# A change to a kernel

A Trainium2 kernel in raw Bass. Each change is traced through the code before it is run; then its result is given, and at the end why.

## The inputs

From the reference program:

~~~python
kernel_name = 'mk_adj_preln_d4_adj_r2_39b4b2'
~~~

The reference program's inputs, by name, type and shape:

~~~text
x: float32 [2048, 256]
adj: float32 [2048, 2048]
L0_gnn_Wks: float32 [8, 256, 64]
L0_gnn_Wqs: float32 [8, 256, 64]
L0_gnn_Wvs: float32 [8, 256, 64]
L0_gnn_Wo: float32 [8, 64, 256]
L1_gnn_W: float32 [256, 256]
L1_gnn_b: float32 [256]
L2_gnn_W1: float32 [128, 256]
L2_gnn_b1: float32 [128]
L2_gnn_W2: float32 [256, 128]
L2_gnn_b2: float32 [256]
L3_gnn_W_node: float32 [256, 256]
L3_gnn_b_node: float32 [256]
L3_gnn_K: float32 [4, 256, 256]
L3_gnn_A_self: float32 [4, 256]
L3_gnn_A_neigh: float32 [4, 256]
~~~

## The kernel

This version passes the check below. Parts that the changes do not touch are left out, as marked.

~~~python
from contextlib import ExitStack
import concourse.bass as bass
from concourse import mybir
F32 = mybir.dt.float32
F32R = mybir.dt.float32r
BF16 = mybir.dt.bfloat16
U8 = mybir.dt.uint8
ALU = mybir.AluOpType
ACT = mybir.ActivationFunctionType
AX = mybir.AxisListType
P = 128
N = 2048
D = 256
HEADS = 8
HD = 64
PAIRS = HEADS // 2
TILES = N // P
DC = D // P
BANK = 512
QUARTERS = N // BANK
CHUNKS = HEADS * QUARTERS
GAT_HEADS = 4
DX = D + GAT_HEADS
# ... lines 24 to 29 left out
HUGE = 3.0e38
def ds(i, size):
    return bass.ds(i * size, size)
def wait(eng, sem, value):
    if isinstance(value, int) and value <= 0:
        return
    eng.wait_ge(sem, value)
def wait_apart(eng, sem, value, passed):
    wait(eng, sem, value)
    if not isinstance(value, int):
        eng.sem_inc(passed, 1)
def stack_queries(eng, q_hi, q_lo, q_stack, p, stacked):
    for half in range(2):
        src = slice(half * HD, (half + 1) * HD)
# ... lines 44 to 48 left out
def project_keys_values(nc, x, adj, q_hi, q_lo, q_stack, k_stack, v, w, ident, eps, mv, rstd, row_sum,
                        col_count, dram):
    with ExitStack() as ctx:
        def sb(name, shape, dt=F32):
            return ctx.enter_context(nc.sbuf_tensor(name, shape, dt))
        def sem(name):
            return ctx.enter_context(nc.semaphore(name))
# ... lines 56 to 60 left out
        xc = sb("a_xc", [P, 2, D])
        hT = sb("a_hT", [P, 2, DC, BANK])
        turn_ps = [ctx.enter_context(nc.psum_tensor(f"a_turn{i}", [P, BANK], F32)) for i in range(2)]
# ... lines 64 to 144 left out
                def statistics(t):
                    if t % TPC == 0:
                        dve.wait_ge(x_loaded[t // TPC], 16)
                    nc.vector.bn_stats(stats[:, t, :], x[:, t, :]).then_inc(ln_step, 1)
                    dve.wait_ge(ln_step, t + 1)
                    nc.vector.bn_aggr(mv[:, t, :], stats[:, t, :]).then_inc(stats_ready, 1)
# ... lines 151 to 190 left out
                def deviation(t):
                    act.wait_ge(stats_ready, t + 1)
                    nc.scalar.activation(std[:, t:t + 1], mv[:, t, 1:2], ACT.Sqrt, bias=eps[:, :])\
                        .then_inc(std_ready, 1)
# ... lines 195 to 227 left out
                def turn(t):
                    pe.wait_ge(centred, t + 1)
                    wait(pe, relu_done, t - 1)
                    for d in range(DC):
                        last = nc.tensor.transpose(turn_ps[t % 2][:, d * P:(d + 1) * P],
                                                   xc[:, t % 2, d * P:(d + 1) * P], ident["i"][:, :])
                    last.then_inc(turned, 1)
# ... lines 235 to 265 left out
def build_mask(nc, dve, adj, own, ident, mask_step, done):
    nc.vector.tensor_scalar(adj, adj, -MASK_VAL, MASK_VAL, ALU.mult, ALU.add).then_inc(mask_step, 1)
    dve.wait_ge(mask_step, done + 1)
    nc.vector.tensor_tensor(own, own, ident["not"][:, :], ALU.mult).then_inc(mask_step, 1)
# ... lines 270 to 276 stand in the diff
        def sem(name):
            return ctx.enter_context(nc.semaphore(name))
        def ps(name):
            return ctx.enter_context(nc.psum_tensor(name, [P, BANK], F32))
        probs = sb("probs", [P, 4, N])
        probs_T = sb("probs_T", [P, 2, 2, BANK])
        xc = sb("b_xc", [P, D])
# ... lines 284 to 293 left out
        T = [ps(f"turn{i}") for i in range(2)]
        O = [ps(f"heads{i}") for i in range(2)]
        M = ps("misc")
        adj_loaded = sem("adj_loaded")
# ... lines 298 to 303 stand in the diff
        x_turned = sem("b_x_turned")
        relu_done = sem("b_relu_done")
# ... lines 306 to 310 left out
        scores_read = sem("scores_read")
# ... lines 312 to 332 left out
        with nc.Block() as block:
            @block.sync
            def _(sp):
                adj_rows = dram["adj"].rearrange("(t p) n -> t p n", p=P)
                def body(t, s, has_prev, has_cur, has_next):
                    if has_next:
                        wait_apart(sp, scores_read, CHUNKS * t, sp_passed)
                        sp.dma_start(mask[:, 1 - s, :], adj_rows[ds(t + 1, 1), :, :].rearrange("a p n -> (a p) n"))\
                            .then_inc(adj_loaded, 16)
                        for p in range(PAIRS):
                            wait_apart(sp, q_split, t + 1, sp_passed)
# ... lines 344 to 349 stand in the diff
                    if has_next:
                        pool.wait_ge(adj_loaded, 16 * (t + 1))
                        wait(pool, counted, t)
                        nc.gpsimd.tensor_tensor(col_count[:, :], mask[:, 1 - s, :], col_count[:, :], ALU.add)\
# ... lines 354 to 357 left out
            def _(dve):
# ... lines 359 to 369 left out
                def mask_scores(t, s, pair, j):
                    half, c = divmod(j, QUARTERS)
# ... lines 372 to 479 left out
            def _(pe):
# ... lines 481 to 533 left out
                def body(t, s, has_prev, has_cur, has_next):
                    for pair in range(PAIRS):
# ... lines 536 to 538 left out
                        for k in range(QUARTERS):
# ... lines 540 to 566 left out
                            if k == 0 and pair == 2 and has_next:
                                wait(pe, x_added, t)
                                pe.wait_ge(inv_copied, g - 1)
                                turn_x(t + 1)
                            if k == 2 and pair == 2 and has_next:
# ... lines 572 to 578 stand in the diff
        def sem(name):
# ... lines 580 to 586 stand in the diff
        xc = sb("c_xc", [P, 2, D])
        hT = sb("c_hT", [P, 2, DC, P])
        y = sb("y", [P, 2, DX])
        yr = sb("yr", [P, D])
        stats = sb("c_stats", [P, 6])
        mv = sb("c_mv", [P, 2, 2])
# ... lines 593 to 602 stand in the diff
        ones_b = sb("ones_b", [P, 1], BF16)
        in_deg_inv = sb("in_deg_inv", [P, TILES])
        r = sb("r", [P, TILES])
        r_any = sb("r_any", [P, TILES])
        scores = sb("gat_scores", [P, TILES, GAT_HEADS])
# ... lines 608 to 610 left out
        y_sum = sb("y_sum", [P, D])
        all_sum_T = sb("all_sum_T", [P, DC, P])
        all_k = sb("all_k", [P, GAT_HEADS, D])
        u = sb("u", [P, 2, D])
        acc = sb("acc", [P, 2, D])
        w2a = sb("w2a", [P, D])
        w2b = sb("w2b", [P, DC, P])
        w2b_T = sb("w2b_T", [P, D])
# ... lines 619 to 625 stand in the diff
        sum_ps = [ps("sum0"), ps("sum1")]
# ... lines 627 to 633 stand in the diff
        prep_pool = sem("prep_pool")
        prep_dve = sem("prep_dve")
        prep_pe = sem("prep_pe")
        prep_act = sem("prep_act")
        ln_step = sem("c_ln_step")
# ... lines 639 to 641 left out
        deg_ready = sem("deg_ready")
        deg_root = sem("deg_root")
        x_step = sem("x_step")
# ... lines 645 to 647 left out
        dense_ready = sem("dense_ready")
        y_step = sem("y_step")
# ... lines 650 to 657 stand in the diff
        gat_exp = sem("gat_exp")
        z_ready = sem("z_ready")
        z_step = sem("z_step")
# ... lines 661 to 668 stand in the diff
            return ap.rearrange("p a d -> p (a d)")
        def over_ticks(eng, tick, first=2, lead=0):
            def peeled(t):
                tick(t, t % 2, lambda lag: 0 <= t - lag < TILES)
            for t in range(first):
                peeled(t)
            with eng.Fori(first // 2, TILES // 2 - lead) as i:
                for s in range(2):
                    tick(2 * i + s, s, lambda lag: True)
            for t in range(TILES - 2 * lead, TILES + 2):
                peeled(t)
        with nc.Block() as block:
            @block.sync
            def _(sp):
# ... lines 683 to 717 stand in the diff
                    sp.dma_start(out_rows[ds(t, 1), :, :].rearrange("a p d -> (a p) d"), acc[:, s, :])\
                        .then_inc(out_stored[s], 16)
                with sp.Fori(0, TILES // 2) as i:
                    for s in range(2):
                        store(2 * i + s, s)
                for s in range(2):
                    wait_apart(sp, out_stored[s], 16 * TILES // 2, sp_passed)
            @block.gpsimd
            def _(pool):
                nc.gpsimd.memset(ones[:, :], 1.0).then_inc(prep_pool, 1)
# ... lines 728 to 733 stand in the diff
                    nc.gpsimd.tensor_tensor(y_sum[:, :], y[:, s, 0:D], y_sum[:, :], ALU.add)\
                        .then_inc(y_summed, 1)
# ... lines 736 to 741 left out
            def _(dve):
                def statistics(n, t, s):
                    nc.vector.bn_stats(stats[:, :], one(x[:, ds(t, 1), :])).then_inc(ln_step, 1)
                    wait_apart(dve, ln_step, n + 1, dve_passed)
                    nc.vector.bn_aggr(mv[:, s, :], stats[:, :]).then_inc(stats_ready, 1)
                def center(n, t, s):
                    own = one(x[:, ds(t, 1), :])
                    dve.wait_ge(std_ready, n + 1)
                    nc.vector.reciprocal(rstd[:, s:s + 1], std[:, s:s + 1]).then_inc(rstd_ready, 1)
                    dve.wait_ge(rstd_ready, n + 1)
                    wait(dve, x_turned, n - 1)
                    nc.vector.tensor_scalar(xc[:, s, :], own, mv[:, s, 0:1], rstd[:, s:s + 1],
                                            ALU.subtract, ALU.mult).then_inc(centred, 1)
                def finish_y(layer, t, s):
                    n = (layer - 1) * TILES + t
                    width = DX if layer == 3 else D
# ... lines 758 to 765 stand in the diff
                            .then_inc(y_step, 1)
                        full = yr[:, :]
                    elif layer == 3:
                        nc.vector.tensor_copy(one(scores[:, ds(t, 1), :]), y[:, s, D:DX]).then_inc(y_step, 1)
# ... lines 770 to 773 left out
                    dve.wait_ge(y_step, YS * n + 2)
                    to = parts[layer % 2]
                    hi = to[:, ds(t, 1), 0, :].rearrange("p a d -> p (a d)")
                    lo = to[:, ds(t, 1), 1, :].rearrange("p a d -> p (a d)")
                    nc.vector.tensor_copy(hi, full).then_inc(y_step, 1)
# ... lines 779 to 829 stand in the diff
                        if live(0):
                            scale = in_deg_inv if layer == 1 else r
                            own = one(x[:, ds(t, 1), :])
                            dve.wait_ge(sums_ready, n + 1)
                            nc.vector.scalar_tensor_tensor(out=own, in0=sum_ps[s][:, 0:D], scalar=scale[:, ds(t, 1)],
                                                           in1=own, op0=ALU.mult, op1=ALU.add).then_inc(x_step, 1)
# ... lines 836 to 875 left out
                def out_tick(t, s, live):
                    if live(0):
                        n = 2 * TILES + t
                        dve.wait_ge(sums_ready, n + 1)
                        wait(dve, x_turned, n + TILES - 1)
                        nc.vector.tensor_copy(u[:, s, :], sum_ps[s][:, 0:D]).then_inc(x_step, 1)
# ... lines 882 to 887 stand in the diff
                        if isinstance(o, int):
                            wait(dve, out_stored[s], 16 * (o // 2))
# ... lines 890 to 892 left out
                        for h in range(GAT_HEADS):
                            src = all_k[:, h, :]
# ... lines 895 to 913 left out
            def _(act):
# ... lines 915 to 923 left out
                def deviation(n, s):
                    act.wait_ge(stats_ready, n + 1)
                    nc.scalar.activation(std[:, s:s + 1], mv[:, s, 1:2], ACT.Sqrt, bias=eps[:, :])\
                        .then_inc(std_ready, 1)
                def widen(n, t, s):
# ... lines 929 to 989 stand in the diff
                    pe.wait_ge(centred, n + 1) if src is xc else pe.wait_ge(x_step, XS * (n - TILES) + 2)
                    wait(pe, h_ready, n)
                    for d in range(DC):
                        last = nc.tensor.transpose(turn_ps[0][:, d * P:(d + 1) * P],
                                                   src[:, s, d * P:(d + 1) * P], ident["i"][:, :])
                    last.then_inc(x_turned, 1)
                def dense(layer, n, s):
                    pe.wait_ge(h_ready, n + 1)
                    wait(pe, y_step, YS * (n - 2) + 1)
                    weights, width = ((w1, D), (w2, D), (w3, DX))[layer - 1]
                    for d in range(DC):
# ... lines 1001 to 1106 stand in the diff
                        o = t - 2
                        pe.wait_ge(h_ready, n - 2 + TILES + 1)
                        wait(pe, z_step, 2 * GAT_HEADS * (o - 1))
# ... lines 1110 to 1116 left out
def build(nc, dram, out):
    with ExitStack() as ctx:
        def sb(name, shape, dt=F32):
            return ctx.enter_context(nc.sbuf_tensor(name, shape, dt))
        x = sb("x", [P, TILES, D])
        ident = {name: sb("ident_" + name, [P, P]) for name in ("i", "not", "bias")}
# ... lines 1123 to 1128 stand in the diff
            w = {"q": heads.enter_context(nc.sbuf_tensor("wq", [P, DC, HEADS * HD], F32)),
# ... lines 1130 to 1143 stand in the diff
def kernel(**inputs):
    import numpy as _np
# ... lines 1146 to 1149 left out
    arrays, dram = {}, {}
    for name in _INS:
        a = _np.ascontiguousarray(inputs[name])
        arrays[f"in_{name}_dram"] = a
        dram[name] = nc.dram_tensor(f"in_{name}_dram", a.shape, _mybir.dt.from_np(a.dtype),
# ... lines 1155 to 1159 left out
~~~

## The check

Each version is built for the chip and then run in the instruction-level simulator with its race detector on. The run must end, and the outputs must be finite and agree with the reference within bounds. A version can fail by a data race, a semaphore race, a deadlock, NaN or inf, wrong values, a read of memory that it has not written, or a refusal by the build. The simulator fills memory that was never written with NaN and refuses most reads of bytes that still belong to an earlier tile.

## Change 1, to the kernel above

~~~diff
--- before.py
+++ after.py
@@ -270,7 +270,8 @@
     dve.wait_ge(mask_step, done + 2)
     nc.vector.tensor_tensor(own, own, ident["bias"][:, :], ALU.add).then_inc(mask_step, 1)
     dve.wait_ge(mask_step, done + 3)
-def attend(nc, x, mask, q_hi, q_lo, q_stack, k_stack, v, w, ident, mv, rstd, row_sum, col_count, dram):
+def attend(nc, x, mask, q_hi, q_lo, q_stack, k_stack, v, w, ident, mv, rstd, row_sum, col_count,
+           w1, bias1, dram):
     with ExitStack() as ctx:
         def sb(name, shape, dt=F32):
             return ctx.enter_context(nc.sbuf_tensor(name, shape, dt))
@@ -298,6 +299,7 @@
         sp_passed = sem("b_sp_passed")
         dve_passed = sem("b_dve_passed")
         mask_step = sem("mask_step")
+        next_loaded = sem("next_loaded")
         counted = sem("counted")
         rows_summed = sem("rows_summed")
         centred = sem("b_centred")
@@ -344,6 +346,14 @@
                             wait_apart(sp, scores_ready, CHUNKS * t + 2 * QUARTERS * (p + 1), sp_passed)
                             stack_queries(sp, q_hi, q_lo, q_stack, p, q_stacked[p])
                 over_tiles(sp, body)
+                sp.dma_start(w1[:, :, :], dram["L1_gnn_W"].rearrange("(c p) o -> p c o", p=P))\
+                    .then_inc(next_loaded, 16)
+                sp.dma_start(bias1[:, :], dram["L1_gnn_b"].rearrange("(a n) -> a n", a=1).broadcast_to([P, D]))\
+                    .then_inc(next_loaded, 16)
+                for n in range(2):
+                    sp.wait_ge(scores_read, CHUNKS * (TILES - 1 + n))
+                    sp.dma_start(mask[:, n, :], adj_rows[n, :, :]).then_inc(next_loaded, 16)
+                sp.wait_ge(next_loaded, 16 * 4)
             @block.gpsimd
             def _(pool):
                 def body(t, s, has_prev, has_cur, has_next):
@@ -572,7 +582,7 @@
                                 pe.wait_ge(inv_copied, g)
                                 project_queries(t + 1)
                 over_tiles(pe, body)
-def graph_layers(nc, x, ident, eps, row_sum, col_count, dram, out):
+def graph_layers(nc, x, adj, ident, eps, row_sum, col_count, w1, bias1, dram, out):
     with ExitStack() as ctx:
         def sb(name, shape, dt=F32):
             return ctx.enter_context(nc.sbuf_tensor(name, shape, dt))
@@ -580,7 +590,6 @@
             return ctx.enter_context(nc.semaphore(name))
         def ps(name):
             return ctx.enter_context(nc.psum_tensor(name, [P, BANK], F32))
-        adj = sb("adj_in", [P, 2, N])
         adj_T = sb("adj_T", [P, TILES, N], U8)
         block_T = sb("block_T", [P, 2, N], F32R)
         parts = [sb(f"parts{i}", [P, TILES, 2, D], F32R) for i in range(2)]
@@ -593,10 +602,9 @@
         std = sb("c_std", [P, 2])
         rstd = sb("c_rstd", [P, 2])
         deg1 = sb("deg1", [P, TILES])
-        w1 = sb("w1", [P, DC, D])
         w2 = sb("w2", [P, DC, D])
         w3 = sb("w3", [P, DC, DX])
-        bias = sb("bias", [P, 3, DX])
+        bias = sb("bias", [P, 2, DX])
         gat_k = sb("gat_k", [P, DC, GAT_HEADS, D])
         ones = sb("ones", [P, P])
         ident_r = sb("ident_r", [P, P], F32R)
@@ -619,7 +627,7 @@
         wn_T = sb("wn_T", [P, DC, D])
         a_bc = sb("a_bc", [P, 2, GAT_HEADS, D])
         va = sb("va", [P, DC, GAT_HEADS])
-        va_junk = sb("va_junk", [P, D])
+        k_a = [all_k[:, :, :], a_bc[:, 1, :, :]]
         b_col = sb("b_col", [P, 1 + DC])
         b_bc = sb("b_bc", [P, 1 + DC, P])
         turn_ps = [ps("c_turn0"), ps("c_turn1")]
@@ -627,7 +635,9 @@
         small_ps = ps("small")
         dense_ps = [ps("dense0"), ps("dense1")]
         z_ps = [[dense_ps[0], dense_ps[1]], [turn_ps[1], ps("z3")]]
-        loaded = sem("weights_loaded")
+        adj_banks = [sum_ps[0], sum_ps[1], turn_ps[1], z_ps[1][1]]
+        w2_loaded = sem("w2_loaded")
+        w3_loaded = sem("w3_loaded")
         sp_passed = sem("c_sp_passed")
         dve_passed = sem("c_dve_passed")
         adj_in = [sem("adj_in0"), sem("adj_in1")]
@@ -650,8 +660,7 @@
         y_split = sem("y_split")
         y_summed = sem("y_summed")
         adj_turned = sem("adj_turned")
-        adj_kept_even = sem("adj_kept_even")
-        adj_kept_odd = sem("adj_kept_odd")
+        adj_kept = sem("adj_kept")
         block_ready = sem("block_ready")
         sums_ready = sem("sums_ready")
         gat_step = sem("gat_step")
@@ -661,8 +670,8 @@
         out_ready = sem("tile_out_ready")
         out_stored = [sem("out_stored0"), sem("out_stored1")]
         QB = BANK // P
-        LOADS = 14
-        VECTORS = 3 + 1 + DC * GAT_HEADS + 1 + DC
+        W2_LOADS = 5
+        W3_LOADS = 2 * DC + 3
         YS = 3
         XS = 2
         def one(ap):
@@ -683,35 +692,36 @@
                 adj_rows = dram["adj"].rearrange("(t p) n -> t p n", p=P)
                 def flat_bc(ap, n):
                     return ap.rearrange("(a n) -> a n", a=1).broadcast_to([P, n])
-                def load_adj(t, s):
-                    sp.dma_start(adj[:, s, :], adj_rows[ds(t, 1), :, :].rearrange("a p n -> (a p) n"))\
-                        .then_inc(adj_in[s], 16)
-                sp.dma_start(w1[:, :, :], dram["L1_gnn_W"].rearrange("(c p) o -> p c o", p=P)).then_inc(loaded, 16)
-                sp.dma_start(bias[:, 0, 0:D], flat_bc(dram["L1_gnn_b"], D)).then_inc(loaded, 16)
-                load_adj(0, 0)
-                load_adj(1, 1)
-                sp.dma_start(w2a[:, :], dram["L2_gnn_W1"]).then_inc(loaded, 16)
-                sp.dma_start(w2b[:, :, :], dram["L2_gnn_W2"].rearrange("(c p) m -> p c m", p=P)).then_inc(loaded, 16)
-                sp.dma_start(bias[:, 1, 0:D], flat_bc(dram["L2_gnn_b2"], D)).then_inc(loaded, 16)
-                sp.dma_start(w3[:, :, 0:D], dram["L3_gnn_W_node"].rearrange("(c p) o -> p c o", p=P)).then_inc(loaded, 16)
-                sp.dma_start(bias[:, 2, 0:D], flat_bc(dram["L3_gnn_b_node"], D)).then_inc(loaded, 16)
+                def next_adj(t, s):
+                    for half in range(2):
+                        cols = slice(half * N // 2, (half + 1) * N // 2)
+                        wait_apart(sp, adj_turned, QUARTERS * (t - 2) + 2 * (half + 1), sp_passed)
+                        sp.dma_start(adj[:, s, cols], adj_rows[ds(t, 1), :, cols].rearrange("a p n -> (a p) n"))\
+                            .then_inc(adj_in[s], 16)
+                sp.dma_start(w2b[:, :, :], dram["L2_gnn_W2"].rearrange("(c p) m -> p c m", p=P))\
+                    .then_inc(w2_loaded, 16)
+                sp.dma_start(w2a[:, :], dram["L2_gnn_W1"]).then_inc(w2_loaded, 16)
+                sp.dma_start(b_col[:, 0:1], dram["L2_gnn_b1"].rearrange("(p a) -> p a", a=1)).then_inc(w2_loaded, 16)
+                sp.dma_start(bias[:, 0, 0:D], flat_bc(dram["L2_gnn_b2"], D)).then_inc(w2_loaded, 16)
+                sp.dma_start(w3[:, :, 0:D], dram["L3_gnn_W_node"].rearrange("(c p) o -> p c o", p=P))\
+                    .then_inc(w2_loaded, 16)
+                next_adj(2, 0)
                 for c in range(DC):
                     sp.dma_start(gat_k[:, c, :, :],
                                  dram["L3_gnn_K"][:, c * P:(c + 1) * P, :].rearrange("h p f -> p h f"))\
-                        .then_inc(loaded, 16)
+                        .then_inc(w3_loaded, 16)
+                next_adj(3, 1)
                 for i, name in enumerate(("L3_gnn_A_self", "L3_gnn_A_neigh")):
                     sp.dma_start(a_bc[:, i, :, :].rearrange("p h f -> p (h f)"),
-                                 flat_bc(dram[name].rearrange("h f -> (h f)"), GAT_HEADS * D)).then_inc(loaded, 16)
-                sp.dma_start(b_col[:, 0:1], dram["L2_gnn_b1"].rearrange("(p a) -> p a", a=1)).then_inc(loaded, 16)
+                                 flat_bc(dram[name].rearrange("h f -> (h f)"), GAT_HEADS * D)).then_inc(w3_loaded, 16)
                 for c in range(DC):
                     sp.dma_start(b_col[:, 1 + c:2 + c],
                                  dram["L3_gnn_b_node"][c * P:(c + 1) * P].rearrange("(p a) -> p a", a=1))\
-                        .then_inc(loaded, 16)
-                with sp.Fori(1, TILES // 2) as i:
+                        .then_inc(w3_loaded, 16)
+                sp.dma_start(bias[:, 1, 0:D], flat_bc(dram["L3_gnn_b_node"], D)).then_inc(w3_loaded, 16)
+                with sp.Fori(2, TILES // 2) as i:
                     for s in range(2):
-                        t = 2 * i + s
-                        wait_apart(sp, adj_turned, QUARTERS * (t - 1), sp_passed)
-                        load_adj(t, s)
+                        next_adj(2 * i + s, s)
                 out_rows = out.rearrange("(t p) d -> t p d", p=P)
                 def store(t, s):
                     wait_apart(sp, out_ready, t + 1, sp_passed)
@@ -728,6 +738,21 @@
                 nc.gpsimd.memset(ones_b[:, :], 1.0).then_inc(prep_pool, 1)
                 nc.gpsimd.memset(y_sum[:, :], 0.0).then_inc(prep_pool, 1)
                 pool.wait_ge(prep_pool, 3)
+                pool.wait_ge(w2_loaded, 16 * W2_LOADS)
+                nc.gpsimd.tensor_tensor(b_bc[:, 0, :], ones[:, :], b_col[:, 0:1].to_broadcast([P, P]), ALU.mult)\
+                    .then_inc(prep_pool, 1)
+                pool.wait_ge(w3_loaded, 16 * W3_LOADS)
+                nc.gpsimd.tensor_tensor(a_bc[:, 0, :, :], a_bc[:, 0, :, :], a_bc[:, 1, :, :], ALU.add)\
+                    .then_inc(prep_pool, 1)
+                pool.wait_ge(prep_pool, 5)
+                for c in range(DC):
+                    nc.gpsimd.tensor_tensor(k_a[c], gat_k[:, c, :, :], a_bc[:, 0, :, :], ALU.mult)\
+                        .then_inc(prep_pool, 1)
+                for c in range(DC):
+                    nc.gpsimd.tensor_tensor(b_bc[:, 1 + c, :], ones[:, :],
+                                            b_col[:, 1 + c:2 + c].to_broadcast([P, P]), ALU.mult)\
+                        .then_inc(prep_pool, 1)
+                pool.wait_ge(prep_pool, 5 + 2 * DC)
                 def add_y(t, s):
                     pool.wait_ge(y_step, YS * (2 * TILES + t) + 1)
                     wait(pool, y_summed, t)
@@ -758,8 +783,8 @@
                     dve.wait_ge(dense_ready, n + 1)
                     if layer == 3:
                         wait(dve, y_summed, t - 1)
-                    nc.vector.tensor_tensor(y[:, s, 0:width], dense_ps[s][:, 0:width], bias[:, layer - 1, 0:width],
-                                            ALU.add).then_inc(y_step, 1)
+                    nc.vector.tensor_tensor(y[:, s, 0:width], dense_ps[s][:, 0:width],
+                                            bias1[:, :] if layer == 1 else bias[:, layer - 2, 0:width], ALU.add).then_inc(y_step, 1)
                     dve.wait_ge(y_step, YS * n + 1)
                     if layer == 2:
                         nc.vector.tensor_scalar(yr[:, :], y[:, s, 0:D], r[:, ds(t, 1)], None, ALU.mult)\
@@ -779,51 +804,40 @@
                     dve.wait_ge(y_step, YS * n + 3)
                     nc.vector.tensor_tensor(lo, full, hi.bitcast(F32), ALU.subtract).then_inc(y_split, 1)
                 nc.vector.tensor_copy(ident_r[:, :], ident["i"][:, :]).then_inc(prep_dve, 1)
-                dve.wait_ge(loaded, 16 * LOADS)
                 dve.wait_ge(prep_pe, 1)
                 nc.vector.reciprocal(in_deg_inv[:, :], small_ps[:, 0:TILES]).then_inc(prep_dve, 1)
+                nc.vector.tensor_scalar(deg1[:, :], row_sum[:, :], 1.0, 1.0 / HUGE, ALU.add, ALU.max)\
+                    .then_inc(deg_ready, 1)
                 def first_tick(t, s, live):
                     if live(0):
-                        statistics(t, t, s)
-                        for q in range(2):
-                            n = QUARTERS * t + 2 * q + 1
-                            dve.wait_ge(adj_turned, n + 1)
-                            nc.vector.tensor_copy(adj_T[:, ds(t, 1), (2 * q + 1) * BANK:(2 * q + 2) * BANK]
-                                                  .rearrange("p a n -> p (a n)"), sum_ps[1][:, :])\
-                                .then_inc(adj_kept_odd, 1)
+                        center(t, t, s)
+                    if live(-1):
+                        statistics(t + 1, t + 1, 1 - s)
                     if live(2):
                         finish_y(1, t - 2, s)
-                    if live(0):
-                        center(t, t, s)
-                over_ticks(dve, first_tick, first=4)
-                dve.wait_ge(prep_pool, 3)
-                nc.vector.tensor_scalar(deg1[:, :], row_sum[:, :], 1.0, 1.0 / HUGE, ALU.add, ALU.max)\
-                    .then_inc(deg_ready, 1)
-                dve.wait_ge(deg_root, 1)
-                nc.vector.reciprocal(deg1[:, :], r_any[:, :]).then_inc(deg_ready, 1)
-                dve.wait_ge(deg_ready, 2)
-                nc.vector.scalar_tensor_tensor(out=r[:, :], in0=row_sum[:, :], scalar=-1.0, in1=deg1[:, :],
-                                               op0=ALU.is_gt, op1=ALU.mult).then_inc(prep_dve, 1)
-                dve.wait_ge(prep_dve, 3)
-                at = 3
-                nc.vector.tensor_tensor(a_bc[:, 0, :, :], a_bc[:, 0, :, :], a_bc[:, 1, :, :], ALU.add)\
-                    .then_inc(prep_dve, 1)
-                dve.wait_ge(prep_dve, at + 1)
-                for c in range(DC):
-                    for h in range(GAT_HEADS):
-                        nc.vector.tensor_tensor_reduce(va_junk[:, :], gat_k[:, c, h, :], a_bc[:, 0, h, :],
-                                                       1.0, 0.0, ALU.mult, ALU.add, va[:, c, h:h + 1])\
+                    if not isinstance(t, int):
+                        return
+                    if t == 0:
+                        dve.wait_ge(deg_root, 1)
+                        nc.vector.reciprocal(deg1[:, :], r_any[:, :]).then_inc(deg_ready, 1)
+                        dve.wait_ge(deg_ready, 2)
+                        nc.vector.scalar_tensor_tensor(out=r[:, :], in0=row_sum[:, :], scalar=-1.0, in1=deg1[:, :],
+                                                       op0=ALU.is_gt, op1=ALU.mult).then_inc(prep_dve, 1)
+                    if t == 3:
+                        dve.wait_ge(prep_pe, 3)
+                        nc.vector.tensor_tensor(bias[:, 0, 0:D], small_ps[:, D:2 * D], bias[:, 0, 0:D], ALU.add)\
                             .then_inc(prep_dve, 1)
-                        dve.wait_ge(prep_dve, at + 2 + c * GAT_HEADS + h)
-                for i in range(1 + DC):
-                    nc.vector.tensor_scalar(b_bc[:, i, :], ones[:, :], b_col[:, i:i + 1], None, ALU.mult)\
-                        .then_inc(prep_dve, 1)
-                dve.wait_ge(prep_pe, 3)
-                nc.vector.tensor_tensor(bias[:, 1, 0:D], small_ps[:, 0:D], bias[:, 1, 0:D], ALU.add)\
-                    .then_inc(prep_dve, 1)
+                    if t == 5:
+                        dve.wait_ge(prep_pool, 5 + DC)
+                        for c in range(DC):
+                            nc.vector.tensor_reduce(va[:, c, :], k_a[c], AX.X, ALU.add).then_inc(prep_dve, 1)
+                statistics(0, 0, 0)
+                over_ticks(dve, first_tick, first=6, lead=1)
                 dve.wait_ge(prep_pe, 6)
-                nc.vector.tensor_copy(bias[:, 2, D:DX], small_ps[:, 0:GAT_HEADS]).then_inc(prep_dve, 1)
-                dve.wait_ge(prep_dve, VECTORS + 2)
+                nc.vector.tensor_copy(bias[:, 1, D:DX], small_ps[:, 0:GAT_HEADS]).then_inc(prep_dve, 1)
+                nc.vector.tensor_copy(w3[:, :, D:DX], small_ps[:, 2 * GAT_HEADS:(2 + DC) * GAT_HEADS]
+                                      .rearrange("p (c h) -> p c h", c=DC)).then_inc(prep_dve, 1)
+                dve.wait_ge(prep_dve, 6 + DC)
                 def layer_tick(layer):
                     def tick(t, s, live):
                         n = (layer - 1) * TILES + t
@@ -882,6 +896,8 @@
                         dve.wait_ge(x_step, XS * n + 1)
                         nc.vector.tensor_tensor(u[:, s, :], sum_ps[s][:, D:2 * D], u[:, s, :], ALU.add)\
                             .then_inc(x_step, 1)
+                    if isinstance(t, int) and t == 2:
+                        dve.wait_ge(prep_act, 6)
                     if live(2):
                         o = t - 2
                         to = acc[:, s, :]
@@ -929,61 +945,71 @@
                     wait(act, sums_ready, n - 1)
                     nc.scalar.activation(block_T[:, s, :], one(adj_T[:, ds(t, 1), :]), ACT.Copy)\
                         .then_inc(block_ready, 1)
+                def keep(t, q):
+                    act.wait_ge(adj_turned, QUARTERS * t + q + 1)
+                    nc.scalar.activation(adj_T[:, ds(t, 1), q * BANK:(q + 1) * BANK].rearrange("p a n -> p (a n)"),
+                                         adj_banks[q][:, :], ACT.Copy).then_inc(adj_kept, 1)
                 def first_tick(t, s, live):
+                    if isinstance(t, int) and t == TILES:
+                        act.wait_ge(adj_kept, QUARTERS)
+                        widen(0, 0, 0)
                     if live(0):
-                        for q in range(2):
-                            n = QUARTERS * t + 2 * q
-                            act.wait_ge(adj_turned, n + 1)
-                            nc.scalar.activation(adj_T[:, ds(t, 1), 2 * q * BANK:(2 * q + 1) * BANK]
-                                                 .rearrange("p a n -> p (a n)"), sum_ps[0][:, :], ACT.Copy)\
-                                .then_inc(adj_kept_even, 1)
+                        keep(t, 0)
+                        keep(t, 1)
                     if live(1):
                         relu(t - 1, 1 - s)
+                    if live(-1):
+                        deviation(t + 1, 1 - s)
                     if live(0):
-                        deviation(t, s)
-                over_ticks(act, first_tick, first=4)
-                act.wait_ge(adj_kept_even, 2 * TILES)
-                act.wait_ge(adj_kept_odd, 2 * TILES)
-                act.wait_ge(deg_ready, 1)
-                nc.scalar.activation(r_any[:, :], deg1[:, :], ACT.Sqrt).then_inc(deg_root, 1)
-                act.wait_ge(prep_pe, 2)
-                nc.scalar.activation(w2b_T[:, :], turn_ps[1][:, 0:D], ACT.Copy).then_inc(prep_act, 1)
-                for d in range(DC):
-                    act.wait_ge(prep_pe, 4 + d)
-                    if d == 0:
-                        nc.scalar.activation(w2[:, :, :].rearrange("p c o -> p (c o)"), dense_ps[0][:, :], ACT.Copy)\
+                        keep(t, 2)
+                        keep(t, 3)
+                    if not isinstance(t, int):
+                        return
+                    if t == 0:
+                        act.wait_ge(deg_ready, 1)
+                        nc.scalar.activation(r_any[:, :], deg1[:, :], ACT.Sqrt).then_inc(deg_root, 1)
+                    if t == 2:
+                        act.wait_ge(prep_pe, 2)
+                        nc.scalar.activation(w2b_T[:, :], small_ps[:, 0:D], ACT.Copy).then_inc(prep_act, 1)
+                    if t == 4:
+                        act.wait_ge(prep_pe, 4)
+                        nc.scalar.activation(w2[:, :, :].rearrange("p c o -> p (c o)"), small_ps[:, :], ACT.Copy)\
                             .then_inc(prep_act, 1)
-                    nc.scalar.activation(wn_T[:, d, :], sum_ps[d][:, 0:D], ACT.Copy).then_inc(prep_act, 1)
-                act.wait_ge(prep_pe, 7)
-                nc.scalar.activation(w3[:, :, D:DX], dense_ps[1][:, 0:DC * GAT_HEADS]
-                                     .rearrange("p (c h) -> p c h", c=DC), ACT.Copy).then_inc(prep_act, 1)
+                    if t == 5:
+                        act.wait_ge(prep_pe, 5)
+                        nc.scalar.activation(wn_T[:, :, :].rearrange("p d o -> p (d o)"), small_ps[:, :], ACT.Copy)\
+                            .then_inc(prep_act, 1)
+                deviation(0, 0)
+                over_ticks(act, first_tick, first=6, lead=1)
                 def layer_tick(layer):
                     def tick(t, s, live):
                         n = (layer - 1) * TILES + t
                         if live(-1):
                             widen(n + 1, t + 1, 1 - s)
+                        elif live(0) and layer < 3:
+                            widen(n + 1, 0, 0)
                         if live(1):
                             relu(n - 1 + TILES, 1 - s, ACT.Relu if layer < 3 else ACT.Copy)
                         if live(0) and layer < 3:
                             deviation(n + TILES, s)
                     return tick
-                def run_layer(layer):
-                    widen((layer - 1) * TILES, 0, 0)
-                    over_ticks(act, layer_tick(layer), lead=1)
-                run_layer(1)
-                run_layer(2)
-                widen(2 * TILES, 0, 0)
+                over_ticks(act, layer_tick(1), lead=1)
+                over_ticks(act, layer_tick(2), lead=1)
                 act.wait_ge(gat_step, 6)
                 for i in (2, 3):
                     nc.scalar.activation(g_tmp[:, i, :, :], g_tmp[:, i, :, :], ACT.Exp).then_inc(gat_exp, 1)
-                act.wait_ge(prep_pe, 8)
-                nc.scalar.activation(all_sum_T[:, :, :], small_ps[:, 0:D].rearrange("p (c n) -> p c n", c=DC),
-                                     ACT.Copy).then_inc(prep_act, 1)
-                act.wait_ge(prep_pe, 9)
-                for i in range(2):
-                    nc.scalar.activation(all_k[:, 2 * i:2 * i + 2, :].rearrange("p h f -> p (h f)"),
-                                         dense_ps[i][:, :], ACT.Copy).then_inc(prep_act, 1)
-                over_ticks(act, layer_tick(3), first=4, lead=1)
+                def last_tick(t, s, live):
+                    layer_tick(3)(t, s, live)
+                    if isinstance(t, int) and t == 0:
+                        act.wait_ge(prep_pe, 7)
+                        nc.scalar.activation(all_sum_T[:, :, :], small_ps[:, 0:D].rearrange("p (c n) -> p c n", c=DC),
+                                             ACT.Copy).then_inc(prep_act, 1)
+                    if isinstance(t, int) and t == 1:
+                        act.wait_ge(prep_pe, 8)
+                        for i in range(2):
+                            nc.scalar.activation(all_k[:, 2 * i:2 * i + 2, :].rearrange("p h f -> p (h f)"),
+                                                 dense_ps[i][:, :], ACT.Copy).then_inc(prep_act, 1)
+                over_ticks(act, last_tick, first=4, lead=1)
             @block.tensor
             def _(pe):
                 def turn(n, s, src):
@@ -1001,106 +1027,144 @@
                         last = nc.tensor.matmul(dense_ps[s][:, 0:width], hT[:, s, d, :], weights[:, d, :],
                                                 start=(d == 0), stop=(d == DC - 1))
                     last.then_inc(dense_ready, 1)
-                def sums(layer, n, t, s):
-                    pe.wait_ge(block_ready, n + 1)
-                    wait(pe, x_step, XS * (n - 1))
+                def sums(layer, n, t, s, nodes=range(TILES)):
                     src = parts[layer % 2]
-                    if layer == 2:
-                        nc.tensor.matmul(sum_ps[s][:, :], ident_r[:, :], src[:, ds(t, 1), :, :],
-                                         start=True, stop=False)
-                    for j in range(TILES):
+                    if nodes[0] == 0:
+                        pe.wait_ge(block_ready, n + 1)
+                        wait(pe, x_step, XS * (n - 1))
+                        if layer == 2:
+                            nc.tensor.matmul(sum_ps[s][:, :], ident_r[:, :], src[:, ds(t, 1), :, :],
+                                             start=True, stop=False)
+                    for j in nodes:
                         last = nc.tensor.matmul(sum_ps[s][:, :], block_T[:, s, j * P:(j + 1) * P],
                                                 src[:, j, :, :], start=(j == 0 and layer != 2),
                                                 stop=(j == TILES - 1))
-                    last.then_inc(sums_ready, 1)
+                    if nodes[-1] == TILES - 1:
+                        last.then_inc(sums_ready, 1)
+                def finish_layer(layer, t, turn_last, make_dense):
+                    n = layer * TILES
+                    if t == TILES:
+                        pe.wait_ge(y_split, n + TILES - 2)
+                        sums(layer + 1, n, 0, 0, range(0, TILES // 2))
+                        turn_last()
+                        sums(layer + 1, n, 0, 0, range(TILES // 2, TILES - 2))
+                        make_dense()
+                    else:
+                        pe.wait_ge(y_split, n + TILES - 1)
+                        sums(layer + 1, n, 0, 0, range(TILES - 2, TILES - 1))
+                        make_dense()
+                        pe.wait_ge(y_split, n + TILES)
+                        sums(layer + 1, n, 0, 0, range(TILES - 1, TILES))
                 pe.wait_ge(prep_pool, 3)
                 for t in range(TILES):
                     last = nc.tensor.matmul(small_ps[:, t:t + 1], col_count[:, t * P:(t + 1) * P], ones_b[:, :],
                                             start=True, stop=True)
                 last.then_inc(prep_pe, 1)
-                pe.wait_ge(loaded, 16 * LOADS)
+                def turn_adj(t, s, q):
+                    wait(pe, adj_kept, QUARTERS * (t - 1) + q + 1)
+                    for b in range(QB):
+                        m = q * QB + b
+                        last = nc.tensor.transpose(adj_banks[q][:, b * P:(b + 1) * P],
+                                                   adj[:, s, m * P:(m + 1) * P], ident["i"][:, :])
+                    last.then_inc(adj_turned, 1)
                 def first_tick(t, s, live):
-                    if live(0):
-                        pe.wait_ge(adj_in[s], (t - s) * 8 + 16)
-                        for q in range(QUARTERS):
-                            if q % 2 == 0:
-                                wait(pe, adj_kept_even, 2 * t + q // 2)
-                            else:
-                                wait(pe, adj_kept_odd, 2 * t + q // 2)
-                            for b in range(QB):
-                                m = q * QB + b
-                                last = nc.tensor.transpose(sum_ps[q % 2][:, b * P:(b + 1) * P],
-                                                           adj[:, s, m * P:(m + 1) * P], ident["i"][:, :])
-                            last.then_inc(adj_turned, 1)
+                    if not live(0):
+                        finish_layer(0, t, lambda: turn(t - 1, 1 - s, xc), lambda: dense(1, t - 2, s))
+                        return
+                    came = (t - s) * 16 - 32
+                    if not isinstance(t, int) or t >= 2:
+                        pe.wait_ge(adj_in[s], came + 16)
+                    turn_adj(t, s, 0)
+                    turn_adj(t, s, 1)
                     if live(1):
                         turn(t - 1, 1 - s, xc)
+                    if not isinstance(t, int) or t >= 2:
+                        pe.wait_ge(adj_in[s], came + 32)
+                    turn_adj(t, s, 2)
                     if live(2):
                         dense(1, t - 2, s)
-                over_ticks(pe, first_tick, first=4)
-                pe.wait_ge(prep_dve, VECTORS)
-                pe.wait_ge(adj_kept_even, 2 * TILES)
-                pe.wait_ge(adj_kept_odd, 2 * TILES)
-                pe.wait_ge(y_split, TILES)
-                for c in range(DC):
-                    last = nc.tensor.transpose(turn_ps[1][:, c * P:(c + 1) * P], w2b[:, c, :], ident["i"][:, :])
-                last.then_inc(prep_pe, 1)
-                pe.wait_ge(prep_act, 1)
-                nc.tensor.matmul(small_ps[:, 0:D], b_bc[:, 0, :], w2b_T[:, :], start=True, stop=True)\
-                    .then_inc(prep_pe, 1)
-                for c in range(DC):
-                    nc.tensor.matmul(dense_ps[0][:, c * D:(c + 1) * D], w2a[:, c * P:(c + 1) * P], w2b_T[:, :],
-                                     start=True, stop=True)
-                for d in range(DC):
-                    for c in range(DC):
-                        last = nc.tensor.transpose(sum_ps[d][:, c * P:(c + 1) * P],
-                                                   w3[:, c, d * P:(d + 1) * P], ident["i"][:, :])
-                    last.then_inc(prep_pe, 1)
-                pe.wait_ge(prep_dve, VECTORS + 1)
-                for d in range(DC):
-                    last = nc.tensor.matmul(small_ps[:, 0:GAT_HEADS], b_bc[:, 1 + d, :], va[:, d, :],
-                                            start=(d == 0), stop=(d == DC - 1))
-                last.then_inc(prep_pe, 1)
-                pe.wait_ge(prep_act, 4)
-                for c in range(DC):
-                    for d in range(DC):
-                        last = nc.tensor.matmul(dense_ps[1][:, c * GAT_HEADS:(c + 1) * GAT_HEADS],
-                                                wn_T[:, d, c * P:(c + 1) * P], va[:, d, :],
-                                                start=(d == 0), stop=(d == DC - 1))
-                last.then_inc(prep_pe, 1)
-                pe.wait_ge(prep_act, 5)
-                pe.wait_ge(prep_dve, VECTORS + 2)
+                    turn_adj(t, s, 3)
+                    if isinstance(t, int):
+                        prepare(t)
+                def prepare(t):
+                    if t == 1:
+                        pe.wait_ge(w2_loaded, 16 * W2_LOADS)
+                        pe.wait_ge(prep_dve, 2)
+                        for c in range(DC):
+                            last = nc.tensor.transpose(small_ps[:, c * P:(c + 1) * P], w2b[:, c, :], ident["i"][:, :])
+                        last.then_inc(prep_pe, 1)
+                    if t == 2:
+                        pe.wait_ge(prep_pool, 4)
+                        pe.wait_ge(prep_act, 1)
+                        nc.tensor.matmul(small_ps[:, D:2 * D], b_bc[:, 0, :], w2b_T[:, :], start=True, stop=True)\
+                            .then_inc(prep_pe, 1)
+                    if t == 3:
+                        pe.wait_ge(prep_dve, 4)
+                        for c in range(DC):
+                            last = nc.tensor.matmul(small_ps[:, c * D:(c + 1) * D], w2a[:, c * P:(c + 1) * P],
+                                                    w2b_T[:, :], start=True, stop=True)
+                        last.then_inc(prep_pe, 1)
+                    if t == 4:
+                        pe.wait_ge(prep_act, 2)
+                        for d in range(DC):
+                            for c in range(DC):
+                                last = nc.tensor.transpose(small_ps[:, (d * DC + c) * P:(d * DC + c + 1) * P],
+                                                           w3[:, c, d * P:(d + 1) * P], ident["i"][:, :])
+                        last.then_inc(prep_pe, 1)
+                    if t == 5:
+                        pe.wait_ge(prep_dve, 4 + DC)
+                        pe.wait_ge(prep_pool, 5 + 2 * DC)
+                        pe.wait_ge(prep_act, 3)
+                        for d in range(DC):
+                            nc.tensor.matmul(small_ps[:, 0:GAT_HEADS], b_bc[:, 1 + d, :], va[:, d, :],
+                                             start=(d == 0), stop=(d == DC - 1))
+                        for c in range(DC):
+                            for d in range(DC):
+                                last = nc.tensor.matmul(small_ps[:, (2 + c) * GAT_HEADS:(3 + c) * GAT_HEADS],
+                                                        wn_T[:, d, c * P:(c + 1) * P], va[:, d, :],
+                                                        start=(d == 0), stop=(d == DC - 1))
+                        last.then_inc(prep_pe, 1)
+                over_ticks(pe, first_tick, first=6)
                 def layer_tick(layer):
                     def tick(t, s, live):
                         n = (layer - 1) * TILES + t
-                        if live(0):
+                        def turn_next():
+                            turn(n - 1 + TILES, 1 - s, xc)
+                        def make_dense():
+                            dense(layer + 1, n - 2 + TILES, s)
+                        if not live(0):
+                            finish_layer(layer, t, turn_next, make_dense)
+                            return
+                        if live(1):
                             sums(layer, n, t, s)
-                        if live(1):
-                            turn(n - 1 + TILES, 1 - s, xc)
+                            turn_next()
                         if live(2):
-                            dense(layer + 1, n - 2 + TILES, s)
+                            make_dense()
                     return tick
-                for layer in (1, 2):
-                    pe.wait_ge(y_split, layer * TILES)
-                    over_ticks(pe, layer_tick(layer))
-                pe.wait_ge(y_split, 3 * TILES)
-                pe.wait_ge(y_summed, TILES)
-                for c in range(DC):
-                    last = nc.tensor.matmul(small_ps[:, c * P:(c + 1) * P], y_sum[:, c * P:(c + 1) * P], ones[:, :],
-                                            start=True, stop=True)
-                last.then_inc(prep_pe, 1)
-                pe.wait_ge(prep_act, 6)
-                pe.wait_ge(y_step, YS * 3 * TILES)
-                for i in range(2):
-                    for c in range(DC):
-                        last = nc.tensor.matmul(dense_ps[i][:, :], all_sum_T[:, c, :],
-                                                gat_k[:, c, 2 * i:2 * i + 2, :],
-                                                start=(c == 0), stop=(c == DC - 1))
-                last.then_inc(prep_pe, 1)
-                pe.wait_ge(prep_act, 8)
+                over_ticks(pe, layer_tick(1))
+                pe.wait_ge(prep_dve, 6 + DC)
+                over_ticks(pe, layer_tick(2))
                 def out_tick(t, s, live):
                     n = 2 * TILES + t
-                    if live(0):
+                    if live(0) and live(1):
                         sums(3, n, t, s)
+                    if isinstance(t, int) and t == 0:
+                        pe.wait_ge(y_summed, TILES)
+                        for c in range(DC):
+                            last = nc.tensor.matmul(small_ps[:, c * P:(c + 1) * P], y_sum[:, c * P:(c + 1) * P],
+                                                    ones[:, :], start=True, stop=True)
+                        last.then_inc(prep_pe, 1)
+                    if isinstance(t, int) and t == 1:
+                        pe.wait_ge(prep_act, 4)
+                        pe.wait_ge(y_step, YS * 3 * TILES)
+                        for i in range(2):
+                            for c in range(DC):
+                                last = nc.tensor.matmul(dense_ps[i][:, :], all_sum_T[:, c, :],
+                                                        gat_k[:, c, 2 * i:2 * i + 2, :],
+                                                        start=(c == 0), stop=(c == DC - 1))
+                        last.then_inc(prep_pe, 1)
+                    if isinstance(t, int) and t == 2:
+                        pe.wait_ge(prep_act, 6)
                     if live(1):
                         turn(n - 1 + TILES, 1 - s, u)
                     if live(2):
@@ -1123,6 +1187,9 @@
         eps = sb("eps", [P, 1])
         col_count = sb("col_count", [P, N], BF16)
         row_sum = sb("row_sum", [P, TILES])
+        mask = sb("mask", [P, 2, N])
+        w1 = sb("w1", [P, DC, D])
+        bias1 = sb("bias1", [P, D])
         with ExitStack() as heads:
             k_stack = heads.enter_context(nc.sbuf_tensor("k_stack", [P, HEADS, N], F32R))
             v = heads.enter_context(nc.sbuf_tensor("v", [P, TILES, HEADS * HD], F32))
@@ -1130,14 +1197,14 @@
                  "o": heads.enter_context(nc.sbuf_tensor("wo", [P, PAIRS, D], F32))}
             mv = heads.enter_context(nc.sbuf_tensor("mean_var", [P, TILES, 2], F32))
             rstd = heads.enter_context(nc.sbuf_tensor("rstd", [P, TILES], F32))
-            mask = heads.enter_context(nc.sbuf_tensor("mask", [P, 2, N], F32))
             q_hi = heads.enter_context(nc.sbuf_tensor("q_hi", [P, PAIRS, P], F32R))
             q_lo = heads.enter_context(nc.sbuf_tensor("q_lo", [P, PAIRS, P], F32R))
             q_stack = heads.enter_context(nc.sbuf_tensor("q_stack", [P, HEADS, 2, P], F32R))
             project_keys_values(nc, x, mask, q_hi, q_lo, q_stack, k_stack, v, w, ident, eps, mv, rstd,
                                 row_sum, col_count, dram)
-            attend(nc, x, mask, q_hi, q_lo, q_stack, k_stack, v, w, ident, mv, rstd, row_sum, col_count, dram)
-        graph_layers(nc, x, ident, eps, row_sum, col_count, dram, out)
+            attend(nc, x, mask, q_hi, q_lo, q_stack, k_stack, v, w, ident, mv, rstd, row_sum, col_count,
+                   w1, bias1, dram)
+        graph_layers(nc, x, mask, ident, eps, row_sum, col_count, w1, bias1, dram, out)
 _INS = ["x", "adj", "L0_gnn_Wks", "L0_gnn_Wqs", "L0_gnn_Wvs", "L0_gnn_Wo", "L1_gnn_W", "L1_gnn_b",
         "L2_gnn_W1", "L2_gnn_b1", "L2_gnn_W2", "L2_gnn_b2", "L3_gnn_W_node", "L3_gnn_b_node",
         "L3_gnn_K", "L3_gnn_A_self", "L3_gnn_A_neigh"]
~~~

### Trace

1. Hunks in order.
 - `attend` gains `w1`, `bias1` and semaphore `next_loaded`; SP gets four tail DMAs into w1, bias1, mask[0], mask[1].
 - `graph_layers` takes `mask` as `adj`; `adj_in` (tensor), `w1`, `va_junk` go; `bias` has 2 rows; `k_a` aliases `all_k` and `a_bc[:, 1]`.
 - `adj_banks` = sum0, sum1, c_turn1, z3; `loaded` becomes `w2_loaded`/`w3_loaded`; one `adj_kept`.
 - SP: `next_adj` loads half rows on `adj_in[s]`.
 - Pool: prep products. DVE and ACT: prep moved into early ticks, `first=6`, `lead=1`.
 - PE: `sums` by node range, `finish_layer`, `turn_adj`, `prepare`, changed `out_tick`.
 - `build`: mask, w1, bias1 outside `heads`.

2. Attend tail. Does the mask reload overwrite live scores data? n=0 waits `scores_read` 32*15=480, so tile 14 (slot 0) is read; n=1 waits 512, so tile 15 (slot 1) is read. Four DMAs share `next_loaded`, but the only wait is 64, their full sum. Adjacency tiles 0 and 1, w1 and bias1 have landed before SP leaves the block, and these tensors live outside `heads`. Closed by `sp.wait_ge(next_loaded, 16 * 4)`.

3. Space. In the graph phase, mask replaces adj_in at 16 KiB, w1 moves out, bias goes 3120 to 2080 B plus 1024 B for bias1, and va_junk's 1024 B goes: a small shrink. The attend phase grows by w1 2048 + bias1 1024 = 3 KiB; its total includes omitted tensors and cannot be formed. PSUM: turn0, turn1, sum0, sum1, small, dense0, dense1, z3 are eight banks.

4. Load counts. w2: w2b, w2a, b_col 0, bias row 0, w3 = 5 = `W2_LOADS`. w3: two gat_k, two a_bc, two b_col, one bias = 7 = 2*2+3. Both semaphores are waited only in full, so mixed completion does no harm.

5. Adjacency loads. SP runs, for t=2, s=0: wait `adj_turned` 2, DMA columns 0:1024 with `.then_inc(adj_in[s], 16)`; wait `adj_turned` 4, DMA columns 1024:2048 onto the same `adj_in[0]`. WAR on the slot: adj_turned 2 means tile 0's quarters 0 and 1 are transposed, 4 means all four. That side closes.

6. Reader side. PE at t=2: `came = (2-0)*16 - 32` = 0, waits `adj_in[0]` >= 16, then transposes quarters 0 and 1 from columns 0:1024. Later it waits 32 and takes quarters 2 and 3. For t=4: 48 and 64; t=15, s=1: came = 192, waits 208 and 224. Totals match seven loaded tiles per slot, 14 DMAs, 224.

 Can >= 16 be met by something other than the first half? The second DMA's issue needs only adj_turned 4, produced by tile 0's quarter 3. PE reaches that with tiles preloaded, without ever waiting on half 0 of tile 2. No wait on `adj_in[0]` separates the DMAs, so both can be in flight during PE's tick 1.

7. Does the queue order them? The Trainium skill's DMA page states that completion is not FIFO per issuing engine, and that with two DMAs in flight on one semaphore the later one's early engine completions can fill the count before the earlier one has landed. Both halves are 128-partition copies. A count of 16 can therefore be, say, nine from half 0 and seven from half 1, and PE would transpose columns not yet written. The two increments to one semaphore are unordered and either can satisfy the wait for 16. The intervening `wait_apart(sp, adj_turned, ...)` orders nothing about half 0. Nothing closes this. The old code had one DMA per slot, the next issued only after PE had transposed that slot, so its intermediate values were unambiguous.

8. Is it repeated? At t=4 half 0 needs adj_turned 10 (tile 2, quarters 0 and 1), which PE reaches after waiting 16; half 1 of tile 2 might even still be in flight then. Half 1 of t=4 needs 12, which again does not depend on half 0 of t=4. The pattern recurs for every tile from 2 to 15.

9. Prep chain, for a deadlock. prep_pe: degree 1, t1→2, t2→3, t3→4, t4→5, t5→6. prep_dve: ident_r 1, in_deg_inv 2, r 3 (tick 0), bias 4 (tick 3), va 5 and 6 (tick 5), bias D:DX 7, w3 8 = 6+DC. prep_act: w2b_T 1, w2 2, wn_T 3. Pool: 3 memsets, 4, 5, k_a 6 and 7, b_bc 8 and 9. PE `prepare(3)` waits prep_dve 4; DVE tick 3 needs dense n=1, made earlier in PE tick 3. `prepare(5)` waits prep_dve 6; DVE tick 5 needs prep_pool 7, and Pool needs w3_loaded, which SP issues after adj_turned 8 (tile 1 done). No cycle. small_ps reuse is guarded each time by prep_act or prep_dve.

10. k_a[1] is written in place over `a_bc[:, 1]`; its last other reader is the sum into `a_bc[:, 0]`, closed by `pool.wait_ge(prep_pool, 5)`. Operands are SBUF only, legal on Pool. all_k is rewritten by ACT in the last layer, after va was consumed.

11. Adjacency banks. `turn_adj(t, s, q)` waits adj_kept 4(t-1)+q+1; ACT keeps quarters in order 0 to 3, so bank q of tile t-1 has been read. sum0 becomes an accumulator at t=16: `sums` waits block_ready 1, from ACT's widen, issued after the keeps of tile 15 on ACT's FIFO queue.

12. finish_layer(0): at t=16, y_split 14 covers nodes 0..13; at 17, y_split 15 covers node 14, dense 15 follows, then y_split 16 covers node 15. DVE makes 14 in tick 15, 15 in tick 16, 16 in tick 17, each after PE's dense. For layer 1, block_ready 17 comes from `widen(n + 1, 0, 0)` at t=15 and x_step 30 frees sum0. No hang. `out_tick` t=1 waits prep_act 4, given in ACT tick 0, and y_step 144; the dense banks are then free.

13. Ranking. The only open item is the `adj_in[s]` sharing: PE's odd-multiple waits (16, 48, ...) can be met by either half's increment, first at tile 2. Data reads of unlanded columns follow from it, but the root and first report should be the ambiguous semaphore. If the detector treated DMAs issued from one queue as completing in order, the rest appears consistent. The forecast is a semaphore race on `adj_in`.

Verdict before the run: it fails with a semaphore race (chance of passing: 21 in 100).

### Result

The version failed with a semaphore race.

~~~text
SemaphoreRace: PE (I-6436) waits for semaphore $166 adj_in0 >= 16, which can be met by SP (I-4772) (incremented it to 16) and also by SP (I-4774) (incremented it to 32): on hardware the wait may pass after either.
~~~

## Trying a fix

Step 7 of the trace found this fault. The message's I-4772 and I-4774 are the first-half and second-half DMAs of tile 2, both adding 16 to adj_in0; I-6436 is PE's wait for 16. Each half of each slot needs its own count; other shared DMA counters are waited in full.

~~~diff
--- before.py
+++ after.py
@@ -641,5 +641,5 @@
         sp_passed = sem("c_sp_passed")
         dve_passed = sem("c_dve_passed")
-        adj_in = [sem("adj_in0"), sem("adj_in1")]
+        adj_in = [[sem(f"adj_in{s}_{half}") for half in range(2)] for s in range(2)]
         prep_pool = sem("prep_pool")
         prep_dve = sem("prep_dve")
@@ -698,5 +698,5 @@
                         wait_apart(sp, adj_turned, QUARTERS * (t - 2) + 2 * (half + 1), sp_passed)
                         sp.dma_start(adj[:, s, cols], adj_rows[ds(t, 1), :, cols].rearrange("a p n -> (a p) n"))\
-                            .then_inc(adj_in[s], 16)
+                            .then_inc(adj_in[s][half], 16)
                 sp.dma_start(w2b[:, :, :], dram["L2_gnn_W2"].rearrange("(c p) m -> p c m", p=P))\
                     .then_inc(w2_loaded, 16)
@@ -1072,7 +1072,7 @@
                         finish_layer(0, t, lambda: turn(t - 1, 1 - s, xc), lambda: dense(1, t - 2, s))
                         return
-                    came = (t - s) * 16 - 32
+                    came = (t - s) * 8
                     if not isinstance(t, int) or t >= 2:
-                        pe.wait_ge(adj_in[s], came + 16)
+                        pe.wait_ge(adj_in[s][0], came)
                     turn_adj(t, s, 0)
                     turn_adj(t, s, 1)
@@ -1080,5 +1080,5 @@
                         turn(t - 1, 1 - s, xc)
                     if not isinstance(t, int) or t >= 2:
-                        pe.wait_ge(adj_in[s], came + 32)
+                        pe.wait_ge(adj_in[s][1], came)
                     turn_adj(t, s, 2)
                     if live(2):
~~~

Tile 2 waits for 16 on each half, tile 15 for 112. A half's next increment follows adj_turned 4t+2 or 4t+4, which PE raises only after waiting for that half of tile t, so no wait has two candidates. Two more semaphores are needed, with no more SBUF. The main risk is a fault in the reordered preparation or layer seams that the first report hid; the recounted chains close, so a pass is likely. Chance of passing: 84 in 100.

The patched version passed the check.

The run confirms that separate counts remove the race in the simulator; the patched version was not run on a chip. The patch cures the fault and gives up no overlap, since halves still load separately. "other shared DMA counters are waited in full" is too broad: it holds for `next_loaded`, `w2_loaded` and `w3_loaded`, but Pool waits for `adj_loaded` at `16 * (t + 1)` and DVE for `out_stored[s]` at `16 * (o // 2)`. "Each half of each slot needs its own count" is too strict as well: with one semaphore per slot, SP could instead wait for each load's full count before it issues the next load on that semaphore, which would give up the overlap of those loads.

## Why change 1 failed

The deciding rule is in the message and in the Trainium skill's DMA page. Completion is not FIFO per issuing engine, and two DMAs in flight on one semaphore can fill a count together before the first has landed.

By that page a chip could transpose columns not yet landed, so harm is possible there (not run). The kernel before change 1 was protected by one DMA per tile on the slot's semaphore, issued for tile t only after `adj_turned` reached `QUARTERS * (t - 1)`.

The trace in hindsight. The forecast before the first run was right, by the real cause. Steps 5 to 7 decided it. Step 13 names only the odd multiples of 16, but step 8 already implies that the waits for even multiples, except the last (224, the full sum), are ambiguous too: tile 4's half 0 can be issued at `adj_turned` 10, before PE waits for 32. Separate counts per half settle both kinds of wait.

Step 3 left the attend-phase space total open because of omitted tensors. The build evidently accepted the kernel, since the simulator reported on it. The patched version keeps the prep chain, node ranges and bank reuse of steps 9 to 12, so its pass settles those for the check. The trace named no second independent fault, and the patched run showed none.

To carry over. When one tile load is split into several DMAs on one semaphore so that a consumer can start on the first part, check whether a later DMA on it, the next tile's included, can be issued before the consumer has waited for the earlier one. The later DMA is safe for that wait if it is ordered after the wait, or after the increments that the wait counted. A release of the old buffer contents gives such an order only where it is raised after one of these.
